# Deformable convolution, selective state-space scan and routed attention/feed-forward image block

A Trainium2 kernel in raw Bass, and a series of changes to it. Each change is traced through the code, then its result is given.

The kernel runs one program per engine and orders them with explicit counting semaphores. In the scan phase the tensor engine spreads delta into three rotating two-bank PSUM slots, the scalar engine turns each slot into decays, the vector and Pool engines form the inputs, and the vector engine scans 64 channels into a ring of 28 states. Fourteen channels make a batch: `cross` multiplies the states with the placed C rows in four chunks alternating between `bank(1)` and `bank(0)`, `copy_cross` moves each chunk to `crossed`, and `pick` gathers the wanted values into `bank(0)`. `gate_batch` multiplies these by the gate and `mix_batch` accumulates the output in `bank(1)`. The last eight channels go through `add_late` in `bank(3)`, and the routed layers follow.

## The inputs

The reference program's inputs, by name, type and shape:

~~~text
x: float32 [8, 32, 16, 16]
L0_conv_offset_w: float32 [18, 32, 3, 3]
L0_conv_offset_b: float32 [18]
L0_conv_weight: float32 [32, 32, 3, 3]
L0_conv_bias: float32 [32]
L1_attn_W_in: float32 [32, 128]
L1_attn_W_delta: float32 [64, 64]
L1_attn_W_B: float32 [64, 64]
L1_attn_W_C: float32 [64, 64]
L1_attn_W_out: float32 [64, 32]
L1_attn_A: float32 [64, 64]
L1_attn_D: float32 [64]
L1_ffn_ffn_w1: float32 [33, 19, 32, 128]
L1_ffn_ffn_b1: float32 [33, 19, 128]
L1_ffn_ffn_w2: float32 [33, 19, 128, 32]
L1_ffn_ffn_b2: float32 [33, 19, 32]
L1_ffn_wq: float32 [33, 19, 32, 32]
L1_ffn_wk: float32 [33, 19, 32, 32]
L1_ffn_wv: float32 [33, 19, 32, 32]
L1_ffn_wo: float32 [33, 19, 32, 32]
L1_ffn_attn_mask: bool [33, 19]
L1_ffn_ffn_mask: bool [33, 19]
~~~

## The kernel

This version passes the check below. Parts that the changes do not touch are left out, as marked.

~~~python
from contextlib import ExitStack
import concourse.bass as bass
from concourse import mybir
B, C, HW = 8, 32, 256
SIDE = 16
PAIRS, HALVES = 4, 2
TAPS = 9
OFFS = 2 * TAPS
DI = 64
LAYERS, OPS, HID = 33, 19, 128
TOK = HALVES * HW
SEQ = PAIRS * HW
GN_EPS = 1e-5
BANK = 512
GROUPS, PER = 4, 16
BATCH, BATCHES = 14, 4
LAST = BATCH * BATCHES
CHUNKS, PLACES, STEP = 4, 16, 8
def columns(sizes):
    at, out = 0, {}
    for name, size in sizes:
        out[name] = (at, at + size)
        at += size
    return out, at
CONST, CONST_W = columns([("offset_b", 1), ("conv_b", 1), ("level", SIDE), ("ident", 128),
                          ("centre", 128), ("pairs", PAIRS), ("onehot", HALVES * (2 * PER - 1)), ("grid", TOK)])
SSM, SSM_W = columns([("w_xs", PAIRS * DI), ("w_delta", 128), ("w_b", 128), ("w_c", 128),
                      ("w_gate", PAIRS * HALVES * 128), ("w_out", HALVES * C), ("a", DI)])
def hybrid_kernel(nc, x, const, offset_w, conv_w, ssm_w, spread_w, masks, steps, w_attn, w_up, w_down, out):
    f32, bf16, i32, u32, u8 = (mybir.dt.float32, mybir.dt.bfloat16, mybir.dt.int32, mybir.dt.uint32, mybir.dt.uint8)
    ALU = mybir.AluOpType
    ACT = mybir.ActivationFunctionType
    AX = mybir.AxisListType
    SCALE = 1.0 / C ** 0.5
    ctx = ExitStack()
    with ctx:
        def sb(name, shape, dt=f32):
            return ctx.enter_context(nc.sbuf_tensor(name, shape, dt))
        def sem(name):
            return ctx.enter_context(nc.semaphore(name))
# ... lines 41 to 65 left out
        POOL = 45312
        pool = sb("pool", [128, POOL])
        used = {"conv": 0, "ssm": 0, "ffn": 0}
        def region(phase, n):
            a = used[phase]
            used[phase] = a + n
            assert used[phase] <= POOL
            return pool[:, a:a + n]
        PADDED = SIDE + 2
        HATS = 8 * 6 * SIDE
# ... lines 76 to 91 left out
        RING = 2 * BATCH
# ... lines 93 to 129 left out
        ps = ctx.enter_context(nc.psum_tensor("ps", [128, 8 * BANK], f32))
        def bank(i, n=1):
            return ps[:, i * BANK:(i + n) * BANK]
        SLOTS = 3
        def on_pool(e):
            return 2 <= e < DI - 4
        def on_dve_upto(e):
            return sum(not on_pool(i) for i in range(e + 1))
        def on_pool_upto(e):
            return sum(on_pool(i) for i in range(e + 1))
        def cross_upto(b, i):
            if b < BATCHES - 1:
                return min(32 * CHUNKS, 32 * CHUNKS * (i + 1) // 9)
            return (18, 36, 56, 78, 102, 128)[i]
        def chunks_done(b, i):
            before = cross_upto(b, i - 1) if i else 0
            return [k for k in range(CHUNKS) if before < 32 * (k + 1) <= cross_upto(b, i)]
        def place_in_batch(e):
            b, i = divmod(e - BATCH - 2, BATCH)
            if b >= BATCHES - 1:
                return BATCHES - 1, e - BATCH * BATCHES - 2
            return b, i
        def slot(e):
            return bank(2 + 2 * ((e + 2) % SLOTS), 2)
# ... lines 154 to 200 left out
        ROWS = 3
        def sampling_chunk(dve, it, j):
            dve.wait_ge(hat_ready, it + 1)
            if it:
                dve.wait_ge(samp_turned, 6 * (it - 1) + 2 * j + 2)
            now = hat[:, it, :, 2 * j:2 * j + 2, :]
            dve.tensor_tensor(samp[j].rearrange("p c (y x) -> p c y x", y=SIDE),
                              now[:, :, 0, :].unsqueeze(3).broadcast_to([128, 8, SIDE, SIDE]),
                              now[:, :, 1, :].unsqueeze(2).broadcast_to([128, 8, SIDE, SIDE]),
                              ALU.mult).then_inc(samp_made[j], 1)
        def column_half(c):
            return slice(c * BANK, (c + 1) * BANK)
        def turn_bank(q):
            return 4 if q == PAIRS - 1 else 2
        def hold(eng, semaphore, value):
            eng.wait_ge(semaphore, value)
            eng.sem_inc(held, 1)
        def load_control(eng, regs):
            eng.load(regs, ctl[0:1, 0:4])
            eng.sem_inc(ctl_read, 1)
        def store(eng, half):
            eng.dma_start(out[half], fin[:, half * HW:(half + 1) * HW]).then_inc(out_stored, 16)
        def control_registers(eng, tag):
            return [eng.alloc_register(f"{tag}_{n}") for n in ("layer", "op", "attn", "ffn")]
        def counters(eng, tag):
            regs = [eng.alloc_register(f"{tag}_{n}") for n in ("steps", "attns", "ffns")]
            for r in regs:
                eng.reg_mov(r, 0)
            return regs
        @block.sync
        def _(sp):
# ... lines 232 to 240 left out
            for p, groups in ((0, (0, 1)), (1, (0, 1)), (2, (0, 1)), (0, (2,)), (1, (2,)), (2, (2,)),
                              (0, (3,)), (1, (3,)), (2, (3,))):
                sp.wait_ge(part_ready[p], 2)
                for g in groups:
                    sp.dma_start(stack[32 * p:32 * p + 32, g * SEQ:(g + 1) * SEQ],
                                 pieces[p][32 * g:32 * g + 32, :]).then_inc(stack_in[g], 16)
            regs = control_registers(sp, "sp")
# ... lines 248 to 251 left out
            with sp.While(lambda: sp.snap(layer) < LAYERS):
                with sp.If(sp.snap(steps_done) > 0):
                    hold(sp, step_over, sp.snap(steps_done))
                sp.reg_add(steps_done, steps_done, 1)
                at = sp.snap(sp.snap(layer) * OPS + sp.snap(op), min_val=0, max_val=LAYERS * OPS - 1)
                sp.dma_start(wup, w_up[bass.ds(at, 1), :, :].rearrange("o c n -> (o c) n").unsqueeze(0)
                             .broadcast_to([PAIRS, C, HID + 1])).then_inc(w_up_in, 16)
                sp.dma_start(wdn, w_down[bass.ds(at, 1), :, :].rearrange("o c n -> (o c) n")).then_inc(w_down_in, 16)
                hold(sp, w_up_in, sp.snap(steps_done) * 16)
                hold(sp, w_down_in, sp.snap(steps_done) * 16)
# ... lines 262 to 267 left out
        def _(pool_e):
            pool_e.memset(ones[:, :], 1.0).then_inc(table_input, 1)
            pool_e.memset(eps[:, :], GN_EPS).then_inc(eps_set, 1)
            pool_e.memset(zero_bf[:, :], 0.0).then_inc(zero_set, 1)
            pool_e.memset(xpad, 0.0).then_inc(pad_zeroed, 1)
            pool_e.wait_ge(spread_in, 16)
# ... lines 274 to 280 left out
            pool_e.tensor_copy(row0_picks[:, :].rearrange("p (k d) -> p k d", k=GROUPS * HALVES),
                               ident.rearrange("p (k j) -> p k j", j=PER)[:, :, 0].unsqueeze(2)
                               .broadcast_to([128, GROUPS * HALVES, DI])).then_inc(row0_picks_ready, 1)
            pool_e.memset(by_place[:, DI:], 0.0).then_inc(places_ready, 1)
            pool_e.tensor_copy(by_place[:, 0:DI].rearrange("p (j g) -> p j g", g=GROUPS),
                               ident.rearrange("p (g b j) -> p b j g", g=GROUPS, b=HALVES)[:, 0]).then_inc(places_ready, 1)
            pool_e.memset(w_gate_late[:, :], 0.0).then_inc(weights_ready, 1)
            pool_e.wait_ge(places_ready, 2)
            for b in range(BATCHES + 1):
                pool_e.tensor_copy(by_row[:, b * 128:(b + 1) * 128].rearrange("p (m k) -> p m k", k=PLACES),
                                   by_place[:, b * BATCH:b * BATCH + PLACES].unsqueeze(1)
                                   .broadcast_to([128, 8, PLACES])).then_inc(places_ready, 1)
            pool_e.wait_ge(ssmw_in, 16)
            pool_e.tensor_copy(a_cols[:, :], wt["a"]).then_inc(weights_ready, 1)
# ... lines 295 to 299 left out
            for b in range(BATCHES):
                at = b * PAIRS * PLACES
                pool_e.tensor_copy(w_gate[:, at:at + PAIRS * PLACES].rearrange("p (q i) -> p q i", q=PAIRS),
                                   by_e[:, :, b * BATCH:b * BATCH + PLACES]).then_inc(weights_ready, 1)
            for half in range(HALVES):
                to = w_gate_late[:, half * 128:(half + 1) * 128].rearrange("p (q b n) -> p q b n", q=PAIRS, b=HALVES)
                pool_e.tensor_copy(to[:, :, half, 0:DI - LAST].rearrange("p q (j g) -> p q g j", g=GROUPS),
                                   by_pair[:, :, half, half, :, LAST // GROUPS:]).then_inc(weights_ready, 1)
            pool_e.wait_ge(ln_out, 1)
            pool_e.memset(c_placed, 0.0).then_inc(cross_zeroed, 1)
            pool_e.memset(crossed, 0.0).then_inc(cross_zeroed, 1)
            pool_e.wait_ge(rows_ready, 1)
            pool_e.wait_ge(blocks_ready, 1)
# ... lines 313 to 317 left out
            pool_e.tensor_tensor(w_mix_late[:, :].rearrange("p (a q c) -> p q a c", a=HALVES, q=PAIRS),
                                 out_rows[:, BATCHES * C:].unsqueeze(1).unsqueeze(1)
                                 .broadcast_to([128, PAIRS, HALVES, C]),
                                 blocks[:, :].rearrange("p (q a) -> p q a", a=HALVES).unsqueeze(3)
                                 .broadcast_to([128, PAIRS, HALVES, C]), ALU.mult).then_inc(weights_ready, 1)
            pool_e.wait_ge(c_ready, 1)
            pool_e.wait_ge(cross_zeroed, 2)
            for half in range(HALVES):
                rows = slice(DI * half, DI * half + DI)
                if half:
                    pool_e.wait_ge(c_placed_ready, 2)
                for r in range(2):
                    pool_e.tensor_copy(
                        c_placed[rows, :].rearrange("p (b r u i) -> p b r u i", r=2, u=4, i=STEP)[:, :, r, 2 * half + r, :],
                        cn[rows, :].rearrange("p (b r i) -> p b r i", r=2, i=STEP)[:, :, r, :]).then_inc(c_placed_ready, 1)
            pool_e.wait_ge(c_placed_ready, 4)
            pool_e.wait_ge(bx_ready, 1)
            for e in range(DI):
                if on_pool(e):
                    n = on_pool_upto(e) - 1
                    pool_e.wait_ge(delta_copied, n + 1)
                    if e >= 3:
                        pool_e.wait_ge(scanned, e - 2)
                    pool_e.tensor_tensor(dbx[e % 3], bx, delta_wide[n % 2], ALU.mult).then_inc(pool_dbx_ready, 1)
            pool_e.wait_ge(pick_done, 2 * (BATCHES - 1))
            pool_e.memset(crossed.rearrange("p (n c) -> p n c", c=PLACES)[:, :, BATCH:], 0.0).then_inc(cross_zeroed, 1)
            for e in range(LAST, DI - 2):
                pool_e.wait_ge(scanned, e + 1)
                of = state[e % RING]
                pool_e.tensor_tensor(of, of, cn, ALU.mult).then_inc(prod_ready, 1)
            pool_e.wait_ge(scanned, DI - 1)
            of = state[(DI - 2) % RING]
            for c in range(2):
                pool_e.tensor_tensor(of[:, column_half(c)], of[:, column_half(c)], cn[:, column_half(c)],
                                     ALU.mult).then_inc(late_prod_ready, 1)
            pool_e.wait_ge(mix_done, 1)
            pool_e.memset(wbd, 0.0).then_inc(wbd_zeroed, 1)
        @block.scalar
        def _(act):
            def bring_in(function, n):
                act.activation(unused[:, 0:1], ones[:, :], function).then_inc(act_step, 1)
                act.wait_ge(act_step, n)
            act.wait_ge(table_input, 1)
            bring_in(ACT.Sqrt, 1)
            act.wait_ge(eps_set, 1)
            act.wait_ge(gn_var, 2)
            act.activation(gsd[:, :], mv[:, :, 1], ACT.Sqrt, bias=eps[:, :]).then_inc(gn_sd, 1)
            def evacuate_filters(n):
                half, side = divmod(n, 2)
                for two in range(2):
                    act.wait_ge(z_done, 2 * n + two + 1)
                    act.activation(zs[:, half, 2 * two:2 * two + 2, side, :], bank(3 + 2 * two, 2)
                                   .rearrange("p (q k) -> p q k", q=2)[:, :, 0:TAPS * C], ACT.Copy).then_inc(z_ready, 1)
            def hats(i):
                act.wait_ge(hat_abs, i + 1)
                v = hat[:, i, :, :, :].rearrange("p c o y -> p (c o y)")
                act.activation(v, v, ACT.Relu, bias=1.0, scale=-1.0).then_inc(hat_ready, 1)
# ... lines 375 to 379 left out
            act.wait_ge(rows_done, 1)
            act.activation(out_rows[:, :], bank(0)[:, 0:(BATCHES + 1) * C], ACT.Copy).then_inc(rows_ready, 1)
            hats(1)
            for it in range(HALVES * ROWS):
                for j in range(3):
                    if it:
                        act.wait_ge(chunk_summed, 3 * (it - 1) + j + 1)
                    for side in range(2):
                        s = 2 * j + side
                        act.wait_ge(samp_turned, 6 * it + s + 1)
                        act.activation(sampT[j][:, 2 * side:2 * side + 2].rearrange("p q h n -> p (q h n)"),
                                       bank(2 + 2 * (s % 3), 2), ACT.Copy).then_inc(turned_ready, 1)
                    if j == 0 and 0 < it < HALVES * ROWS - 1:
                        hats(it + 1)
            def layer_norm(n):
                act.wait_ge(ln_cen, n + 1)
                act.activation(sq[:, :], bank(1), ACT.Square).then_inc(ln_sq, 1)
                act.wait_ge(ln_var, n + 1)
                act.activation(root[:, :], bank(2)[:, 0:16], ACT.Sqrt, bias=eps[:, :]).then_inc(ln_sd, 1)
            layer_norm(0)
            bring_in(ACT.Silu, 2)
            act.wait_ge(xs_done, 1)
            act.activation(xs, bank(4, 2), ACT.Copy).then_inc(xs_ready, 1)
            act.wait_ge(gate_in_done, 1)
            act.activation(gate, bank(6, 2), ACT.Silu).then_inc(gate_ready, 1)
            for c in range(2):
                act.wait_ge(delta_done, c + 1)
                act.activation(pieces[0][:, column_half(c)], bank(2 + c), ACT.Copy).then_inc(part_ready[0], 1)
            for c in range(2):
                act.wait_ge(part_rest, c + 1)
                act.activation(pieces[1][:, column_half(c)], rest[:, column_half(c)], ACT.Copy)\
                   .then_inc(part_ready[1], 1)
            bring_in(ACT.Exp, 3)
            act.wait_ge(c_done, 2)
            act.activation(cn, bank(4, 2), ACT.Copy).then_inc(c_ready, 1)
            def copy_cross(b, k):
                pair, side = divmod(k, 2)
                act.wait_ge(cross_done, CHUNKS * b + k + 1)
                if b:
                    act.wait_ge(pick_done, 2 * (b - 1) + pair + 1)
                mine = crossed[:, pair * SEQ:(pair + 1) * SEQ]
                if b < BATCHES - 1:
                    to = mine.rearrange("p (s q n) -> p s q n", s=2, q=PAIRS)[:, side, :, 0:BATCH * STEP]
                    of = bank((k + 1) % 2)[:, 0:PAIRS * BATCH * STEP].rearrange("p (q n) -> p q n", q=PAIRS)
                else:
                    act.wait_ge(cross_zeroed, 3)
                    to = mine.rearrange("p (i s q c) -> p s q c i", i=STEP, s=2, q=PAIRS)[:, side, :, 0:BATCH, :]
                    of = bank((k + 1) % 2)[:, 0:PAIRS * BATCH * STEP].rearrange("p (q c i) -> p q c i", q=PAIRS, i=STEP)
                act.activation(to, of, ACT.Copy).then_inc(cross_copied, 1)
            act.wait_ge(cross_zeroed, 2)
            act.wait_ge(weights_ready, 2)
            for e in range(DI):
                j, g = divmod(e, GROUPS)
                act.wait_ge(delta_spread, e + 1)
                if on_pool(e):
                    n = on_pool_upto(e) - 1
                    if n >= 2:
                        act.wait_ge(pool_dbx_ready, n - 1)
                    act.activation(delta_wide[n % 2], slot(e), ACT.Copy).then_inc(delta_copied, 1)
                    act.wait_ge(delta_copied, n + 1)
                elif e < DI - 1:
                    act.wait_ge(dbx_ready, on_dve_upto(e))
                if e == DI - 1:
                    copy_cross(BATCHES - 1, CHUNKS - 1)
                    act.wait_ge(dbx_ready, on_dve_upto(e))
                decay = slot(e).rearrange("p (q n) -> p q n", q=PAIRS)
                act.activation(decay[:, :, 1:HW], decay[:, :, 1:HW], ACT.Exp,
                               scale=a_cols[:, PER * g + j:PER * g + j + 1]).then_inc(da_ready, 1)
                act.activation(decay[:, :, 0], zero_bf[:, 0:PAIRS], ACT.Copy).then_inc(da_ready, 1)
                if BATCH + 2 <= e < DI - 1:
                    b, i = place_in_batch(e)
                    for k in chunks_done(b, i):
                        copy_cross(b, k)
            act.wait_ge(late_gate_in, 1)
            act.activation(gate_late, bank(2)[:, 0:HW], ACT.Silu).then_inc(late_gate_ready, 1)
            bring_in(ACT.Sqrt, 4)
            layer_norm(1)
            regs = control_registers(act, "act")
            steps_done, attns, ffns = counters(act, "act")
            act.wait_ge(ctl_ready, 1)
            load_control(act, regs)
            with act.While(lambda: act.snap(regs[0]) < LAYERS):
                act.reg_add(steps_done, steps_done, 1)
                with act.If(act.snap(regs[2]) > 0):
                    a = act.snap(attns)
                    at = act.snap(act.snap(regs[0]) * OPS + act.snap(regs[1]), min_val=0, max_val=LAYERS * OPS - 1)
                    act.dma_start(wat, w_attn[bass.ds(at, 1), :, :].rearrange("o c n -> (o c) n").unsqueeze(0)
                                  .broadcast_to([PAIRS, C, 128])).then_inc(w_attn_in, 16)
                    act.activation(unused[:, 1:2], ones[:, :], ACT.Exp).then_inc(exp_table, 1)
                    act.wait_ge(exp_table, a + 1)
                    act.wait_ge(qkv_done, 3 * a + 1)
                    act.activation(qs, bank(0), ACT.Copy).then_inc(qv_ready, 1)
                    act.wait_ge(qkv_done, 3 * a + 3)
                    act.activation(vs, bank(2), ACT.Copy).then_inc(qv_ready, 1)
                    for q in range(PAIRS):
                        act.wait_ge(max_ready, PAIRS * a + q + 1)
# ... lines 476 to 482 left out
                    act.wait_ge(ri_turn_done, a + 1)
                    act.activation(ri_turned, bank(1), ACT.Copy).then_inc(ri_turned_ready, 1)
                    act.reg_add(attns, attns, 1)
                with act.If(act.snap(regs[3]) > 0):
# ... lines 487 to 503 left out
        def _(dve):
            made = [0]
            def step(ins):
                ins.then_inc(dve_step, 1)
                made[0] += 1
            def settle():
                dve.wait_ge(dve_step, made[0])
# ... lines 511 to 529 left out
            dve.wait_ge(const_in, 16)
            dve.tensor_reduce(blocks[:, :], ident.rearrange("p (m k) -> p m k", k=PLACES), AX.X, ALU.add)\
               .then_inc(blocks_ready, 1)
            dve.wait_ge(off_done, 1)
            dve.scalar_tensor_tensor(off, bank(2), part["offset_b"], part["grid"], ALU.add, ALU.add)\
               .then_inc(off_ready, 1)
            def distances(i):
                kk, half = divmod(i, HALVES)
                pos = bank(1)[:, half * HW:(half + 1) * HW].rearrange("p (c o) -> p c o", c=8)[:, :, 6 * kk:6 * kk + 6]
                v = hat[:, i, :, :, :]
                dve.tensor_tensor(v, pos.unsqueeze(3).broadcast_to([128, 8, 6, SIDE]),
                                  part["level"].unsqueeze(1).unsqueeze(1).broadcast_to([128, 8, 6, SIDE]),
                                  ALU.subtract).then_inc(hat_diff, 1)
                dve.wait_ge(hat_diff, i + 1)
                flat = v.rearrange("p c o y -> p (c o y)")
                dve.scalar_tensor_tensor(flat, flat, -1.0, flat, ALU.mult, ALU.max).then_inc(hat_abs, 1)
# ... lines 546 to 554 left out
            def layer_norm(n, dst):
                dve.wait_ge(ln_sq, n + 1)
                step(dve.tensor_copy(cen[:, :], bank(1)))
                dve.wait_ge(ln_sd, n + 1)
                step(dve.reciprocal(inv[:, :], root[:, :]))
                settle()
                dve.tensor_copy(inv_wide[:, :].rearrange("p (k c) -> p k c", k=16),
                                inv[:, :].unsqueeze(2).broadcast_to([128, 16, C])).then_inc(ln_inv, 1)
                dve.wait_ge(ln_turned, n + 1)
                return dve.tensor_tensor(dst[:, :], cen[:, :], bank(2), ALU.mult)
# ... lines 565 to 587 left out
            def added(e):
                dve.wait_ge(delta_spread, e + 1)
                if e >= 3:
                    dve.wait_ge(scanned, e - 2)
                dve.tensor_tensor(dbx[e % 3], bx, slot(e), ALU.mult).then_inc(dbx_ready, 1)
            def may_scan(e):
                if on_pool(e):
                    dve.wait_ge(pool_dbx_ready, on_pool_upto(e))
                else:
                    dve.wait_ge(dbx_ready, on_dve_upto(e))
                dve.wait_ge(da_ready, 2 * e + 2)
                if e >= RING:
                    dve.wait_ge(cross_done, CHUNKS * ((e - RING) // BATCH + 1))
            def gate_batch(b):
                dve.wait_ge(gate_ready, 1)
                dve.wait_ge(pick_done, 2 * b + 2)
                mine = gate[:, 2 * 128 * b:2 * 128 * (b + 1)]
                dve.tensor_tensor(mine, bank(0)[:, 0:2 * 128], mine, ALU.mult).then_inc(batch_gated, 1)
            added(0)
            for e in range(DI - 1):
# ... lines 608 to 610 left out
                dve.tensor_tensor_scan(state[e % RING], slot(e), dbx[e % 3], 0.0, ALU.mult, ALU.add)\
                   .then_inc(scanned, 1)
                if e >= 2 * BATCH and e % BATCH == 0:
                    gate_batch(e // BATCH - 2)
# ... lines 615 to 660 left out
            def publish(n):
                dve.tensor_copy(ctl[:, 1:2], idx[:, 0:1]).then_inc(ctl_words, 1)
                dve.wait_ge(ctl_step, 6 * n + 5)
                dve.tensor_copy(ctl[:, 0:1], cur[:, :]).then_inc(ctl_words, 1)
                dve.wait_ge(ctl_words, 2 * n + 2)
                dve.wait_ge(ctl_step, 6 * n + 6)
                dve.sem_inc(ctl_ready, 1)
                dve.load(regs, ctl[0:1, 0:4])
# ... lines 669 to 684 left out
                    def attention_step(ins):
                        ins.then_inc(attn_step, 1)
                        chain[0] += 1
                        dve.wait_ge(attn_step, 5 * a + chain[0])
                    def maxima(q):
                        dve.wait_ge(score_done, PAIRS * a + q + 1)
                        m = slice(4 * q, 4 * q + 4)
                        attention_step(dve.tensor_reduce(mx[:, m], bank(4 + 2 * (q % 2), 2)
                                                         .rearrange("p (c k) -> p c k", c=4), AX.X, ALU.max))
                        dve.tensor_scalar(nm[:, m], mx[:, m], -SCALE, None, ALU.mult).then_inc(max_ready, 1)
                    def turned(q):
                        dve.wait_ge(probT_done, PAIRS * a + q + 1)
                        dve.tensor_copy(pt[q % 2], bank(turn_bank(q), 2)).then_inc(probT_ready, 1)
# ... lines 698 to 730 left out
        def _(pe):
            def quad(q):
                return slice(C * q, C * q + C)
            def offset_taps(taps):
                for t in taps:
                    dy, dx = divmod(t, 3)
                    ins = pe.matmul(bank(2), offw[:, t * 128:(t + 1) * 128], xpad[:, :, dy:dy + SIDE, dx:dx + SIDE],
                                    start=t == 0, stop=t == TAPS - 1)
                return ins
# ... lines 740 to 752 left out
            def turn_out_rows():
                pe.wait_ge(ssmw_in, 16)
                pe.wait_ge(places_ready, 2 + BATCHES + 1)
                for b in range(BATCHES + 1):
                    ins = pe.matmul(bank(0)[:, b * C:(b + 1) * C],
                                    by_row[:, b * 128:(b + 1) * 128], wt["w_out"][:, 0:C], start=True, stop=True)
                ins.then_inc(rows_done, 1)
            def keep_warm(n, at=7):
                for _ in range(n):
                    pe.matmul(bank(at), zero_bf[:, 0:128], zero_bf[:, :], start=True, stop=True)
# ... lines 763 to 791 left out
            def tap_sum(it, j):
                kk, half = divmod(it, HALVES)
                k = 3 * kk + j
                pe.wait_ge(turned_ready, 6 * it + 2 * j + 2)
                for hh in range(2):
                    for q in range(PAIRS):
                        ins = pe.matmul(bank(0)[quad(q), half * HW:(half + 1) * HW],
                                        zs[:, half, q, hh, k * C:(k + 1) * C],
                                        sampT[j][:, q, hh, :], start=False, stop=False)
                ins.then_inc(chunk_summed, 1)
            chunks = [(it, j) for it in range(HALVES * ROWS) for j in range(3)]
            for n, chunk in enumerate(chunks):
                turn(*chunk)
                if n == 0:
                    pe.wait_ge(x_in, 16 * HALVES)
                    pe.wait_ge(rows_ready, 1)
                    pe.matmul(bank(0), ident, xq[:, :], start=True, stop=False)
                if n:
                    tap_sum(*chunks[n - 1])
            tap_sum(*chunks[-1])
            pe.matmul(bank(0), zero_bf[:, 0:128], zero_bf[:, :], start=False, stop=True).then_inc(conv_done, 1)
            def layer_norm(n, src):
                pe.wait_ge(ln_in, n + 1)
                pe.matmul(bank(1), part["centre"], src[:, :], start=True, stop=True).then_inc(ln_cen, 1)
                keep_warm(4)
                pe.wait_ge(ln_sq, n + 1)
                for c in range(4):
                    ins = pe.matmul(bank(2)[:, PAIRS * c:PAIRS * (c + 1)], sq[:, c * 128:(c + 1) * 128], part["pairs"],
                                    start=True, stop=True)
                ins.then_inc(ln_var, 1)
                keep_warm(4)
                pe.wait_ge(ln_inv, n + 1)
                for c in range(4):
                    ins = pe.transpose(bank(2)[:, c * 128:(c + 1) * 128], inv_wide[:, c * 128:(c + 1) * 128], ident)
                ins.then_inc(ln_turned, 1)
            layer_norm(0, t1)
            def project(at, weights, inc):
                for c in range(2):
                    pe.matmul(bank(at + c), weights, xs[:, column_half(c)], start=True, stop=True).then_inc(inc, 1)
            pe.wait_ge(weights_ready, 3 + BATCHES)
            pe.wait_ge(ln_out, 1)
            for q in range(PAIRS):
                for half in range(HALVES):
                    ins = pe.matmul(bank(4, 2)[DI * half:DI * half + DI, q * HW:(q + 1) * HW],
                                    wt["w_xs"][:, q * DI:(q + 1) * DI], tn[:, half * HW:(half + 1) * HW],
                                    start=True, stop=True)
            ins.then_inc(xs_done, 1)
            tokens = tn[:, :].rearrange("p (h s w r) -> p s w h r", h=HALVES, s=2, w=8)
            for b in range(BATCHES):
                for s in range(2):
                    ins = pe.matmul(bank(6 + b // 2)[DI * s:DI * s + DI, (b % 2) * HW:(b % 2 + 1) * HW],
                                    w_gate[:, b * DI:(b + 1) * DI], tokens[:, s], start=True, stop=True)
            ins.then_inc(gate_in_done, 1)
            pe.wait_ge(xs_ready, 1)
# ... lines 846 to 850 left out
            def spread_row0(g):
                for p in range(3):
                    for c in range(2):
                        if g == 0:
                            pe.wait_ge(part_ready[p], c + 1)
                        ins = pe.matmul(slot(g)[:, column_half(c)], row0_picks[:, g * 128:(g + 1) * 128],
                                        pieces[p][:, column_half(c)], start=p == 0, stop=p == 2)
                ins.then_inc(delta_spread, 1)
            def spread_delta(e):
                j, g = divmod(e, GROUPS)
                if e == 0:
                    pe.wait_ge(gate_ready, 1)
                if e == 1:
                    pe.wait_ge(part_rest, 2)
                if e == 2:
                    pe.wait_ge(c_ready, 1)
                if e >= SLOTS:
                    pe.wait_ge(scanned, e - SLOTS + 1)
                if j == 0:
                    spread_row0(g)
                    return
                if j == 1:
                    pe.wait_ge(stack_in[g], 16 * 3)
                for c in range(2):
                    ins = pe.matmul(slot(e)[:, column_half(c)], picks[:, j * 128:(j + 1) * 128],
                                    stack[0:96, g * SEQ + c * BANK:g * SEQ + (c + 1) * BANK], start=True, stop=True)
                ins.then_inc(delta_spread, 1)
            in_ring = states.rearrange("p (e q t) -> p e q t", e=RING, q=PAIRS)
            def cross(b, at):
                k, rest_at = divmod(at, 32)
                pair, side = divmod(k, 2)
                q, rest_at = divmod(rest_at, 8)
                r, c = divmod(rest_at, 4)
                if rest_at == 0 and q == 0:
                    if k == 1 and b:
                        pe.wait_ge(batch_gated, b)
                    if CHUNKS * b + k >= 2:
                        pe.wait_ge(cross_copied, CHUNKS * b + k - 1)
                t0 = side * 128 + (pair * 4 + c) * 16 + r * STEP
                first = (b % 2) * BATCH
                col = (q * HW + t0) // STEP * 32
                ins = pe.matmul(bank((k + 1) % 2)[quad(c), q * BATCH * STEP:(q + 1) * BATCH * STEP],
                                c_placed[:, col:col + 32], in_ring[:, first:first + BATCH, q, t0:t0 + STEP],
                                start=r == 0, stop=r == 1)
                if at % 32 == 31:
                    ins.then_inc(cross_done, 1)
            def pick(b, pair, places):
                pe.wait_ge(cross_copied, CHUNKS * b + CHUNKS)
                mine = crossed[:, pair * SEQ:(pair + 1) * SEQ]
                mine = mine.rearrange("p (m i) -> p i m", i=STEP) if b < BATCHES - 1 else mine.rearrange("p (i m) -> p i m", i=STEP)
                for i in places:
                    ins = pe.matmul(bank(0)[:, pair * 128:(pair + 1) * 128].rearrange("p (x i) -> p x i", i=STEP)[:, :, i],
                                    mine[:, i], ident.rearrange("p (x i) -> p x i", i=STEP)[:, :, i],
                                    start=True, stop=True)
                if i == STEP - 1:
                    ins.then_inc(pick_done, 1)
            def add_late(e, q):
                n = e - LAST
                return pe.matmul(bank(3)[quad(q), 0:HW], chosen[:, PER - 1 - n:3 * PER - 1 - n],
                                 state[e % RING][:, q * HW:(q + 1) * HW], start=False, stop=e == DI - 1)
            mix = bank(1).rearrange("p (h s w r) -> p s w h r", h=HALVES, s=2, w=8)
            def mix_batch(b):
                pe.wait_ge(batch_gated, b + 1)
                for s in range(2):
                    at = (2 * b + s) * 128
                    pe.matmul(mix[:, s], w_mix[:, at:at + 128], gate[:, b * HW:(b + 1) * HW],
                              start=False, stop=False)
            for e in range(DI):
                spread_delta(e)
                if e == BATCH + 2:
                    pe.wait_ge(c_placed_ready, 4)
                if e >= BATCH + 2:
                    b, i = place_in_batch(e)
                    done = cross_upto(b, i - 1) if i else 0
                    if i == 0:
                        pe.wait_ge(scanned, BATCH * (b + 1))
                    for at in range(done, cross_upto(b, i)):
                        cross(b, at)
                    if b < BATCHES - 1 and i >= 10:
                        pair, two = divmod(i - 10, 2)
                        pick(b, pair, range(STEP // 2 * two, STEP // 2 * (two + 1)))
            pe.wait_ge(weights_ready, 7 + BATCHES)
            pe.wait_ge(cross_copied, CHUNKS * BATCHES - 1)
            pe.matmul(bank(1), zero_bf[:, 0:128], zero_bf[:, :], start=True, stop=False)
            for b in range(BATCHES - 1):
                mix_batch(b)
            for pair in range(2):
                pick(BATCHES - 1, pair, range(STEP))
            pe.wait_ge(scanned, DI - 2)
            for half in range(HALVES):
                ins = pe.matmul(bank(2)[:, 0:HW], w_gate_late[:, half * 128:(half + 1) * 128],
                                tn[:, half * HW:(half + 1) * HW], start=half == 0, stop=half == 1)
            ins.then_inc(late_gate_in, 1)
            pe.wait_ge(chosen_ready, 2)
            pe.matmul(bank(3)[:, 0:HW], zero_bf[:, 0:128], zero_bf[:, 0:HW], start=True, stop=False)
            for e in range(LAST, DI - 2):
                pe.wait_ge(prod_ready, e - LAST + 1)
                for q in range(PAIRS):
                    add_late(e, q)
            for c in range(2):
                pe.wait_ge(late_prod_ready, c + 1)
                pe.wait_ge(last_prod_ready, c + 1)
                for e in (DI - 2, DI - 1):
                    for q in (2 * c, 2 * c + 1):
                        ins = add_late(e, q)
            ins.then_inc(y_done, 1)
            mix_batch(BATCHES - 1)
            pe.wait_ge(gated_ready, 1)
            for half in range(HALVES):
                ins = pe.matmul(bank(1)[:, half * HW:(half + 1) * HW], w_mix_late[:, half * 128:(half + 1) * 128],
                                gate_late, start=False, stop=half == 1)
            ins.then_inc(mix_done, 1)
            layer_norm(1, t2)
            regs = control_registers(pe, "pe")
            steps_done, attns, ffns = counters(pe, "pe")
            def first_token(n):
                pe.wait_ge(h_ready, n)
                pe.matmul(bank(3)[0:1, 0:32], h[:, 0:1], ident[:, 0:C], start=True, stop=True).then_inc(row_done, 1)
            first_token(1)
            keep_warm(14)
            pe.wait_ge(ctl_ready, 1)
            load_control(pe, regs)
            with pe.While(lambda: pe.snap(regs[0]) < LAYERS):
                pe.reg_add(steps_done, steps_done, 1)
                keep_warm(10)
                with pe.If(pe.snap(regs[2]) > 0):
# ... lines 977 to 980 left out
                    for w in range(2):
                        pe.matmul(bank(w), wbd[:, w, :], h[:, :], start=True, stop=True).then_inc(qkv_done, 1)
                    for c in range(4):
                        ins = pe.matmul(bank(2)[:, c * 128:(c + 1) * 128], h[:, c * 128:(c + 1) * 128], wbd[:, 2, :],
                                        start=True, stop=True)
                    ins.then_inc(qkv_done, 1)
                    pe.wait_ge(qv_ready, 2 * a + 1)
                    pe.wait_ge(k_ready, a + 1)
                    def scores(q):
                        if q >= 2:
                            pe.wait_ge(exp_done, 16 * a + 4 * q - 4)
                        for half in range(HALVES):
                            for t in range(2):
                                c0 = half * HW + t * 128
                                ins = pe.matmul(bank(4 + 2 * (q % 2) + half)[:, t * HW:(t + 1) * HW],
                                                qs[quad(q), c0:c0 + 128], ks[quad(q), half * HW:(half + 1) * HW],
                                                start=True, stop=True)
                        ins.then_inc(score_done, 1)
                    def turn_probabilities(q):
# ... lines 1000 to 1002 left out
                        for half in range(HALVES):
                            for kt in range(2):
                                for t in range(2):
                                    at = ((half * 2 + kt) * 2 + t) * 128
                                    ins = pe.transpose(bank(turn_bank(q), 2)[:, at:at + 128],
                                                       es[q % 2][:, 2 * half + t, kt * 128:kt * 128 + 128], ident)
                        ins.then_inc(probT_done, 1)
                    def values_times_probabilities(q0):
                        pe.wait_ge(probT_ready, PAIRS * a + q0 + 2)
                        for half in range(HALVES):
                            for kt in range(2):
                                for q in (q0, q0 + 1):
                                    v0 = (2 * half + kt) * 128 + C * q
                                    ins = pe.matmul(bank(0)[quad(q), half * HW:(half + 1) * HW], vs[:, v0:v0 + C],
                                                    pt[q % 2][:, (2 * half + kt) * HW:(2 * half + kt + 1) * HW],
                                                    start=kt == 0, stop=kt == 1)
                        return ins
# ... lines 1020 to 1030 left out
                    for c in range(4):
                        ins = pe.transpose(bank(1)[:, c * 128:(c + 1) * 128], ri_wide[:, c * 128:(c + 1) * 128], ident)
                    ins.then_inc(ri_turn_done, 1)
                    values_times_probabilities(2).then_inc(pv_done, 1)
                    keep_warm(4)
                    pe.wait_ge(head_ready, a + 1)
                    pe.matmul(bank(1), wbd[:, 3, :], ot, start=True, stop=True).then_inc(attn_out, 1)
                    keep_warm(4)
                    pe.reg_add(attns, attns, 1)
                with pe.If(pe.snap(regs[3]) > 0):
                    f = pe.snap(ffns)
                    pe.wait_ge(w_up_in, pe.snap(steps_done) * 16)
                    pe.wait_ge(h_ready, 1 + pe.snap(attns) + f)
                    pe.matmul(bank(1)[:, 0:1], wup[quad(0), 0:HID], h[quad(0), 0:1], start=True, stop=True)\
                      .then_inc(first_up_done, 1)
                    for q in range(PAIRS):
# ... lines 1047 to 1063 left out
def _constants(np):
# ... lines 1065 to 1076 left out
    return {"pairs": pairs, "onehot": onehot.reshape(128, -1), "level": np.tile(level, (128, 1)),
            "ident": np.eye(128, dtype=np.float32), "centre": centre,
            "grid": grid.reshape(128, TOK)}
def _packed(np, where, width, parts):
    out = np.zeros((128, width), np.float32)
    for name, (a, b) in where.items():
        out[:, a:b] = parts[name]
    return out
def kernel(**inputs):
# ... lines 1086 to 1090 left out
    def quad_rows(a):
        return np.tile(a, (PAIRS, 1))
    def block_diagonal(a, n):
        out = np.zeros((n, a.shape[0], n, a.shape[1]), a.dtype)
        for i in range(n):
            out[i, :, i] = a
        return out.reshape(n * a.shape[0], n * a.shape[1])
    def group_columns(a):
        bd = block_diagonal(a, HALVES).reshape(128, HALVES, GROUPS, PER)
        return bd.transpose(0, 2, 1, 3).reshape(128, 128)
# ... lines 1101 to 1116 left out
    ssm = {"w_xs": block_diagonal(w_in[:, :DI], PAIRS), "w_delta": group_columns(g["L1_attn_W_delta"]),
           "w_b": block_diagonal(g["L1_attn_W_B"], HALVES), "w_c": block_diagonal(g["L1_attn_W_C"], HALVES),
           "w_gate": block_diagonal(w_gate.reshape(C, -1), PAIRS),
           "w_out": w_out.reshape(128, HALVES * C), "a": np.tile(g["L1_attn_A"].T, (HALVES, 1))}
# ... lines 1121 to 1126 left out
    arrays = {
# ... lines 1128 to 1131 left out
        "spread_dram": np.tile(np.eye(32, dtype=np.float32), (3, 1)).astype(ml_dtypes.bfloat16),
# ... lines 1133 to 1137 left out
    aps = [nc.dram_tensor(k, a.shape, mybir.dt.from_np(a.dtype), kind="ExternalInput").ap() for k, a in arrays.items()]
    out = nc.dram_tensor("out_dram", (B, C, HW), mybir.dt.float32, kind="ExternalOutput").ap()
# ... lines 1140 to 1144 left out
~~~

## The check

Each version is built for the chip and then run in the instruction-level simulator with its race detector on. The run must end, and the outputs must be finite and agree with the reference within bounds. A version can fail by a data race (a PSUM bank conflict among them), a semaphore race, a deadlock, NaN or inf, wrong values, a read of memory that it has not written, or a refusal by the build. The simulator fills memory that was never written with NaN and refuses most reads of bytes that still belong to an earlier tile.

## Change 1, to the kernel above

~~~diff
--- before.py
+++ after.py
@@ -339,8 +339,6 @@
                     if e >= 3:
                         pool_e.wait_ge(scanned, e - 2)
                     pool_e.tensor_tensor(dbx[e % 3], bx, delta_wide[n % 2], ALU.mult).then_inc(pool_dbx_ready, 1)
-            pool_e.wait_ge(pick_done, 2 * (BATCHES - 1))
-            pool_e.memset(crossed.rearrange("p (n c) -> p n c", c=PLACES)[:, :, BATCH:], 0.0).then_inc(cross_zeroed, 1)
             for e in range(LAST, DI - 2):
                 pool_e.wait_ge(scanned, e + 1)
                 of = state[e % RING]
@@ -417,15 +415,10 @@
                 act.wait_ge(cross_done, CHUNKS * b + k + 1)
                 if b:
                     act.wait_ge(pick_done, 2 * (b - 1) + pair + 1)
-                mine = crossed[:, pair * SEQ:(pair + 1) * SEQ]
-                if b < BATCHES - 1:
-                    to = mine.rearrange("p (s q n) -> p s q n", s=2, q=PAIRS)[:, side, :, 0:BATCH * STEP]
-                    of = bank((k + 1) % 2)[:, 0:PAIRS * BATCH * STEP].rearrange("p (q n) -> p q n", q=PAIRS)
-                else:
-                    act.wait_ge(cross_zeroed, 3)
-                    to = mine.rearrange("p (i s q c) -> p s q c i", i=STEP, s=2, q=PAIRS)[:, side, :, 0:BATCH, :]
-                    of = bank((k + 1) % 2)[:, 0:PAIRS * BATCH * STEP].rearrange("p (q c i) -> p q c i", q=PAIRS, i=STEP)
-                act.activation(to, of, ACT.Copy).then_inc(cross_copied, 1)
+                to = crossed[:, pair * SEQ:(pair + 1) * SEQ].rearrange("p (i s q c) -> p s q c i", i=STEP, s=2, q=PAIRS)
+                act.activation(to[:, side, :, 0:BATCH, :],
+                               bank((k + 1) % 2)[:, 0:PAIRS * BATCH * STEP].rearrange("p (q c i) -> p q c i", q=PAIRS, i=STEP),
+                               ACT.Copy).then_inc(cross_copied, 1)
             act.wait_ge(cross_zeroed, 2)
             act.wait_ge(weights_ready, 2)
             for e in range(DI):
@@ -437,16 +430,13 @@
                         act.wait_ge(pool_dbx_ready, n - 1)
                     act.activation(delta_wide[n % 2], slot(e), ACT.Copy).then_inc(delta_copied, 1)
                     act.wait_ge(delta_copied, n + 1)
-                elif e < DI - 1:
-                    act.wait_ge(dbx_ready, on_dve_upto(e))
-                if e == DI - 1:
-                    copy_cross(BATCHES - 1, CHUNKS - 1)
+                else:
                     act.wait_ge(dbx_ready, on_dve_upto(e))
                 decay = slot(e).rearrange("p (q n) -> p q n", q=PAIRS)
                 act.activation(decay[:, :, 1:HW], decay[:, :, 1:HW], ACT.Exp,
                                scale=a_cols[:, PER * g + j:PER * g + j + 1]).then_inc(da_ready, 1)
                 act.activation(decay[:, :, 0], zero_bf[:, 0:PAIRS], ACT.Copy).then_inc(da_ready, 1)
-                if BATCH + 2 <= e < DI - 1:
+                if e >= BATCH + 2:
                     b, i = place_in_batch(e)
                     for k in chunks_done(b, i):
                         copy_cross(b, k)
@@ -896,11 +886,10 @@
                     ins.then_inc(cross_done, 1)
             def pick(b, pair, places):
                 pe.wait_ge(cross_copied, CHUNKS * b + CHUNKS)
-                mine = crossed[:, pair * SEQ:(pair + 1) * SEQ]
-                mine = mine.rearrange("p (m i) -> p i m", i=STEP) if b < BATCHES - 1 else mine.rearrange("p (i m) -> p i m", i=STEP)
                 for i in places:
+                    at = (pair * STEP + i) * 128
                     ins = pe.matmul(bank(0)[:, pair * 128:(pair + 1) * 128].rearrange("p (x i) -> p x i", i=STEP)[:, :, i],
-                                    mine[:, i], ident.rearrange("p (x i) -> p x i", i=STEP)[:, :, i],
+                                    crossed[:, at:at + 128], ident.rearrange("p (x i) -> p x i", i=STEP)[:, :, i],
                                     start=True, stop=True)
                 if i == STEP - 1:
                     ins.then_inc(pick_done, 1)
@@ -915,6 +904,10 @@
                     at = (2 * b + s) * 128
                     pe.matmul(mix[:, s], w_mix[:, at:at + 128], gate[:, b * HW:(b + 1) * HW],
                               start=False, stop=False)
+            def keep_busy(n):
+                for _ in range(n):
+                    pe.matmul(bank(0)[:, PAIRS * BATCH * STEP:BANK], zero_bf[:, 0:128],
+                              zero_bf[:, PAIRS * BATCH * STEP:BANK], start=True, stop=True)
             for e in range(DI):
                 spread_delta(e)
                 if e == BATCH + 2:
~~~

The change stores `crossed` in one layout for every batch, drops the third zeroing, copies the last chunk after the decay of the last step, and defines `keep_busy` without calling it. Two things are to be checked: whether the places of `crossed` from `BATCH` up are zero whenever `pick` reads them, and whether the last `cross_copied` increment can arrive while the tensor engine waits in `pick`.

`pool_e.memset(crossed, 0.0)` clears all of `crossed`, and `act.wait_ge(cross_zeroed, 2)` stands ahead of the first copy. For every batch `to` splits the 1024 columns of a pair as `(i s q c)`, 8 by 2 by 4 by 16, and the copy writes `0:BATCH`, places 0 to 13. Places 14 and 15 are written by the memset alone. `pick` reads 128 columns from `(pair * STEP + i) * 128`, one block in the same order, so it meets zeros there in all four batches.

`chunks_done(3, 5)` is `[3]`, so the sixteenth copy follows the decay of step 63. Ahead of it the scalar engine waits for `delta_spread` 64, `dbx_ready` 6, `cross_done` 16 and `pick_done` 6. The tensor engine issues the first, third and fourth in its loop, before the last `pick`. `added(63)` asks for `delta_spread` 64 and `scanned` 61, and `may_scan(60)` for `cross_done` 12. None of these counts includes an increment behind the waiting `pick`, so `cross_copied` reaches 16.

Verdict: it passes the check.

Result: the version passed the check.

## Change 2, to the kernel above

~~~diff
--- before.py
+++ after.py
@@ -929,14 +929,8 @@
                     if b < BATCHES - 1 and i >= 10:
                         pair, two = divmod(i - 10, 2)
                         pick(b, pair, range(STEP // 2 * two, STEP // 2 * (two + 1)))
+            pe.wait_ge(scanned, DI - 2)
             pe.wait_ge(weights_ready, 7 + BATCHES)
-            pe.wait_ge(cross_copied, CHUNKS * BATCHES - 1)
-            pe.matmul(bank(1), zero_bf[:, 0:128], zero_bf[:, :], start=True, stop=False)
-            for b in range(BATCHES - 1):
-                mix_batch(b)
-            for pair in range(2):
-                pick(BATCHES - 1, pair, range(STEP))
-            pe.wait_ge(scanned, DI - 2)
             for half in range(HALVES):
                 ins = pe.matmul(bank(2)[:, 0:HW], w_gate_late[:, half * 128:(half + 1) * 128],
                                 tn[:, half * HW:(half + 1) * HW], start=half == 0, stop=half == 1)
@@ -944,6 +938,12 @@
             pe.wait_ge(chosen_ready, 2)
             pe.matmul(bank(3)[:, 0:HW], zero_bf[:, 0:128], zero_bf[:, 0:HW], start=True, stop=False)
             for e in range(LAST, DI - 2):
+                if e == DI - 4:
+                    for pair in range(2):
+                        pick(BATCHES - 1, pair, range(STEP))
+                    pe.matmul(bank(1), zero_bf[:, 0:128], zero_bf[:, :], start=True, stop=False)
+                    for b in range(BATCHES - 1):
+                        mix_batch(b)
                 pe.wait_ge(prod_ready, e - LAST + 1)
                 for q in range(PAIRS):
                     add_late(e, q)
~~~

The change moves the last batch's `pick`, the clearing of `bank(1)` and the first `mix_batch` calls into the `add_late` loop, and drops the separate `cross_copied` wait. Two things are to be checked: whether the waits now ahead of that `pick` can be met without its `pick_done` increments, and whether `bank(1)` is cleared only after its last `copy_cross` read.

Ahead of the moved `pick` the tensor engine waits for `scanned` 62, `weights_ready` 11, `prod_ready` 4 and `cross_copied` 16, and for `chosen_ready`, which guards an operand of `add_late`. The scan loop calls `gate_batch` with `e // BATCH - 2`, 0 to 2, asking for `pick_done` 6 and no more. Batches 0 to 2 give those six increments by step 57. The Pool engine asks for 6 before its third zeroing, and its products for 56 to 59 need `scanned` 60. `copy_cross` asks for `2 * (b - 1) + pair + 1`, which is 6 for the last chunk. Counts 7 and 8 are wanted only by the gating of batch 3, so these waits are met.

`copy_cross` reads `bank((k + 1) % 2)`, so `bank(1)` is read by chunks 0 and 2, the last time by the fifteenth copy. Both `pick` calls wait for `cross_copied` 16, and only sixteen copies exist, so all have completed. The clearing matmul stands behind those calls on the tensor queue, hence after that read.

Verdict: it passes the check.

Result: the version passed the check.

## Change 3, on top of change 1

~~~diff
--- before.py
+++ after.py
@@ -922,14 +922,8 @@
                     if b < BATCHES - 1 and i >= 10:
                         pair, two = divmod(i - 10, 2)
                         pick(b, pair, range(STEP // 2 * two, STEP // 2 * (two + 1)))
+            pe.wait_ge(scanned, DI - 2)
             pe.wait_ge(weights_ready, 7 + BATCHES)
-            pe.wait_ge(cross_copied, CHUNKS * BATCHES - 1)
-            pe.matmul(bank(1), zero_bf[:, 0:128], zero_bf[:, :], start=True, stop=False)
-            for b in range(BATCHES - 1):
-                mix_batch(b)
-            for pair in range(2):
-                pick(BATCHES - 1, pair, range(STEP))
-            pe.wait_ge(scanned, DI - 2)
             for half in range(HALVES):
                 ins = pe.matmul(bank(2)[:, 0:HW], w_gate_late[:, half * 128:(half + 1) * 128],
                                 tn[:, half * HW:(half + 1) * HW], start=half == 0, stop=half == 1)
@@ -937,6 +931,12 @@
             pe.wait_ge(chosen_ready, 2)
             pe.matmul(bank(3)[:, 0:HW], zero_bf[:, 0:128], zero_bf[:, 0:HW], start=True, stop=False)
             for e in range(LAST, DI - 2):
+                if e == DI - 4:
+                    for pair in range(2):
+                        pick(BATCHES - 1, pair, range(STEP))
+                    pe.matmul(bank(1), zero_bf[:, 0:128], zero_bf[:, :], start=True, stop=False)
+                    for b in range(BATCHES - 1):
+                        mix_batch(b)
                 pe.wait_ge(prod_ready, e - LAST + 1)
                 for q in range(PAIRS):
                     add_late(e, q)
~~~

The change moves the last batch's `pick`, the clearing of `bank(1)` and the first three `mix_batch` calls to step `DI - 4` of the `add_late` loop. Two things are to be checked: whether the `cross_copied` wait inside `pick` covers the clearing of `bank(1)`, and whether the sums open in `bank(3)` survive the matmuls now placed between `add_late` calls.

`copy_cross` reads `bank(1)` for `k` 0 and 2, and chunk 2 of the last batch is the fifteenth of sixteen copies. `pick` begins with `pe.wait_ge(cross_copied, CHUNKS * b + CHUNKS)`, 16 here. Each copy adds one and there is one copy per chunk, so the count is full only when all sixteen have completed. The clearing of `bank(1)` stands behind both `pick` calls in the tensor engine's program, so the dropped wait for 15 is contained in the wait for 16.

The sums in `bank(3)` are opened by one matmul with `start=True`, and `add_late` adds to them with `start=False`. At step 60, after the sums of 56 to 59, the inserted matmuls write `bank(0)` in `pick` and `bank(1)` in the clearing and in `mix_batch`. The Trainium skill's page "PSUM — Partial Sum Buffer" states that a starting matmul clears written bits only in the 2 KiB bank of its output. `bank(3)` is the fourth bank, so its bits stay set. `add_late` for 60 to 63 keeps accumulating on the partial sums.

Verdict: it passes the check.

Result: the version passed the check.

## Change 4, on top of change 1

~~~diff
--- before.py
+++ after.py
@@ -904,10 +904,6 @@
                     at = (2 * b + s) * 128
                     pe.matmul(mix[:, s], w_mix[:, at:at + 128], gate[:, b * HW:(b + 1) * HW],
                               start=False, stop=False)
-            def keep_busy(n):
-                for _ in range(n):
-                    pe.matmul(bank(0)[:, PAIRS * BATCH * STEP:BANK], zero_bf[:, 0:128],
-                              zero_bf[:, PAIRS * BATCH * STEP:BANK], start=True, stop=True)
             for e in range(DI):
                 spread_delta(e)
                 if e == BATCH + 2:
@@ -937,6 +933,12 @@
             pe.wait_ge(chosen_ready, 2)
             pe.matmul(bank(3)[:, 0:HW], zero_bf[:, 0:128], zero_bf[:, 0:HW], start=True, stop=False)
             for e in range(LAST, DI - 2):
+                if e == DI - 4:
+                    for pair in range(2):
+                        pick(BATCHES - 1, pair, range(STEP))
+                    pe.matmul(bank(1), zero_bf[:, 0:128], zero_bf[:, :], start=True, stop=False)
+                    for b in range(BATCHES - 1):
+                        mix_batch(b)
                 pe.wait_ge(prod_ready, e - LAST + 1)
                 for q in range(PAIRS):
                     add_late(e, q)
~~~

The change deletes the definition of `keep_busy` and adds the last batch's `pick`, the clearing of `bank(1)` and three `mix_batch` calls to the `add_late` loop, keeping the earlier block. Two things are to be checked: whether `bank(1)` ends with each batch counted once, and whether every `pick` write to `bank(0)` is ordered against the reads in `gate_batch`.

The kept block clears `bank(1)` with `start=True` and adds batches 0 to 2. The new block does the same again at `e == DI - 4`: its clearing matmul overwrites all 512 columns with zeros, and three `mix_batch` calls add on top. `mix_batch(BATCHES - 1)` runs once after the loop. On the chip each batch would end up counted once in `bank(1)`.

The kept `pick` calls for batch 3 bring `pick_done` from 6 to 8. `mix_batch(BATCHES - 1)` waits for `batch_gated` 4, so `gate_batch` runs for batch 3: it waits for `pick_done` 8 and then reads `bank(0)[:, 0:2 * 128]` on the vector engine. The new `pick` writes the same columns of `bank(0)` on all 128 partitions.

Its only wait, `cross_copied` 16, is already met. The tensor waits in between include `scanned` 62 and `prod_ready` 4, both fed by scans of the loop that come before that read. `batch_gated` 4 is awaited only after the `add_late` loop. The second `pick` can write while the vector engine reads, a bank collision on the chip too.

Verdict: it fails with a data race.

Result: the version failed with a data race.

~~~text
PsumBankConflict: PSUM bank conflict (core 0): PE WRITE(ps) and the earlier DVE READ(ps) both use PSUM bank 0, partitions 0-31, and nothing orders them: the earlier instruction is DVE instruction #131 and engine PE is only synchronized with DVE instructions through #125. Two engines may not access one 2048-byte PSUM bank within the same 32-partition quadrant at the same time, reads included and whether or not their bytes overlap (here partitions 0-127 on DVE and 0-127 on PE): the bank is one single-ported RAM per partition and the hardware does not arbitrate. On trn2 the NEFF runs to completion and NRT reports TRAINIUM_NC_ERROR_TYPE_PSUM_COLLISION (NRT_EXEC_COMPLETED_WITH_ERR, code 1004), a colliding read can return corrupted data and a colliding Activation or DVE write is mostly dropped; measured for every pairing of a PE write, an Activation read or write and a DVE read or write in one block, clean across quadrants and across banks. Order the two with a semaphore wait, or put them on different banks. (neuron-cc's scheduler fences such pairs, in a pass concourse does not run; Tile serializes the accesses to each PSUM bank.)
[cut]
~~~

## Change 5, on top of change 3

~~~diff
--- before.py
+++ after.py
@@ -886,10 +886,11 @@
                     ins.then_inc(cross_done, 1)
             def pick(b, pair, places):
                 pe.wait_ge(cross_copied, CHUNKS * b + CHUNKS)
+                mine = crossed[:, pair * SEQ:(pair + 1) * SEQ]
+                mine = mine.rearrange("p (m i) -> p i m", i=STEP) if b < BATCHES - 1 else mine.rearrange("p (i m) -> p i m", i=STEP)
                 for i in places:
-                    at = (pair * STEP + i) * 128
                     ins = pe.matmul(bank(0)[:, pair * 128:(pair + 1) * 128].rearrange("p (x i) -> p x i", i=STEP)[:, :, i],
-                                    crossed[:, at:at + 128], ident.rearrange("p (x i) -> p x i", i=STEP)[:, :, i],
+                                    mine[:, i], ident.rearrange("p (x i) -> p x i", i=STEP)[:, :, i],
                                     start=True, stop=True)
                 if i == STEP - 1:
                     ins.then_inc(pick_done, 1)
@@ -904,10 +905,6 @@
                     at = (2 * b + s) * 128
                     pe.matmul(mix[:, s], w_mix[:, at:at + 128], gate[:, b * HW:(b + 1) * HW],
                               start=False, stop=False)
-            def keep_busy(n):
-                for _ in range(n):
-                    pe.matmul(bank(0)[:, PAIRS * BATCH * STEP:BANK], zero_bf[:, 0:128],
-                              zero_bf[:, PAIRS * BATCH * STEP:BANK], start=True, stop=True)
             for e in range(DI):
                 spread_delta(e)
                 if e == BATCH + 2:
~~~

The change makes `pick` view `crossed` as `(m i)` for all batches but the last and as `(i m)` for the last, and deletes the definition of `keep_busy`. Two things are to be checked: whether no call to `keep_busy` remains, and whether `pick` reads `crossed`, for each batch, in the order in which `copy_cross` wrote it.

`keep_busy` is a local function of the tensor program. The version it starts from holds its `def`, and the loop over `range(DI)` goes from the `pick` calls straight to `pe.wait_ge(scanned, DI - 2)`. Deleting the definition removes no matmul and leaves no dangling name there.

`copy_cross` writes every batch as `(i s q c)`. With `m` for the 128 values of `(s q c)`, the value of step `i` and place `m` lies at column `128 * i + m` of its pair. For the last batch `pick` uses `(i m)` and reads that column.

For batches 0 to 2 it uses `(m i)` and reads column `8 * m + i`. The two agree only where `7 * m = 127 * i`, at (0, 0) and (127, 7), two of 1024 columns. For `i = 1`, `m = 1` it reads column 9, which holds step 0 of place 9. All waits stand as they were and the bytes are written, so the run ends. `gate_batch` multiplies scrambled values for three of four batches into the output.

Verdict: it gives wrong values.

Result: the version gave wrong values.

~~~text
output 0 (8, 32, 16, 16): relative error 1.027e+00 (under 2e-2 is asked for); farthest at (2, 13, 14, 0): -11.835719108581543 for 10.620848655700684
~~~

## Change 6, on top of change 3

~~~diff
--- before.py
+++ after.py
@@ -430,7 +430,10 @@
                         act.wait_ge(pool_dbx_ready, n - 1)
                     act.activation(delta_wide[n % 2], slot(e), ACT.Copy).then_inc(delta_copied, 1)
                     act.wait_ge(delta_copied, n + 1)
-                else:
+                elif e < DI - 1:
+                    act.wait_ge(dbx_ready, on_dve_upto(e))
+                if e == DI - 1:
+                    copy_cross(BATCHES - 1, CHUNKS - 1)
                     act.wait_ge(dbx_ready, on_dve_upto(e))
                 decay = slot(e).rearrange("p (q n) -> p q n", q=PAIRS)
                 act.activation(decay[:, :, 1:HW], decay[:, :, 1:HW], ACT.Exp,
@@ -904,10 +907,6 @@
                     at = (2 * b + s) * 128
                     pe.matmul(mix[:, s], w_mix[:, at:at + 128], gate[:, b * HW:(b + 1) * HW],
                               start=False, stop=False)
-            def keep_busy(n):
-                for _ in range(n):
-                    pe.matmul(bank(0)[:, PAIRS * BATCH * STEP:BANK], zero_bf[:, 0:128],
-                              zero_bf[:, PAIRS * BATCH * STEP:BANK], start=True, stop=True)
             for e in range(DI):
                 spread_delta(e)
                 if e == BATCH + 2:
~~~

The change adds a `copy_cross` of the last chunk ahead of the last step's decay, leaves the `e >= BATCH + 2` condition as it is, and deletes the definition of `keep_busy`. Two things are to be checked: whether `cross_copied` reaches the count that `pick` awaits only after the final copy, and whether no call to `keep_busy` remains.

At step 63 the new branch calls `copy_cross(BATCHES - 1, CHUNKS - 1)` ahead of the decay. After the decay `e >= BATCH + 2` holds, `chunks_done(3, 5)` is `[3]`, and the same chunk is copied again. Fifteen copies precede, so the first of the two brings `cross_copied` to 16, the count that `pick` awaits, and the second to 17.

Both copies write places 0 to 13 of side 1 in pair 1 of `crossed`. The second waits for `cross_done` 16 and `pick_done` 6. `cross_done` 16 stands behind a tensor wait for `cross_copied` 14, and `dbx_ready` 6 comes from `added`, which waits for `delta_spread` and `scanned`. None includes the sixteenth copy, so two scalar writes to the same columns are unordered.

The released `pick` may also read `crossed` and overwrite `bank(0)` under the second copy, which harms a chip. The pair of scalar writes is met first, because it exists once the second copy issues. The printed tensor loop holds no call to `keep_busy`, so its deletion is harmless.

Verdict: it fails with a data race.

Result: the version failed with a data race.

~~~text
RaceCondition: Single-core race (core 0)
WRITE(pool) without proper synchronization with prior op WRITE(pool) which is Activation instruction #264, but this WRITE is only synchronized with Activation instructions through #260.
Prior Instruction I-942 : ACT Activation wait:S[pick_done]>=6 out=[dt.float32@pool_set+11328:[[45312, 128], [16, 4], [1, 14], [128, 8]]] in=[dt.float32@ps_set:[[4096, 128], [1, 448]], 0, 1, 0] func=ActivationFunctionType.Copy  update:S[cross_copied]++1
Current Instruction I-948 : ACT Activation wait:S[pick_done]>=6 out=[dt.float32@pool_set+11328:[[45312, 128], [16, 4], [1, 14], [128, 8]]] in=[dt.float32@ps_set:[[4096, 128], [1, 448]], 0, 1, 0] func=ActivationFunctionType.Copy  update:S[cross_copied]++1
~~~
